# A change to a kernel

A Trainium2 kernel in raw Bass. Each change is traced through the code before it is run; then its result is given, and at the end why.

## The inputs

From the reference program:

~~~python
kernel_name = 'mk_audio_tower_d1_tok_audfeat1024_r4_018d99'
~~~

The reference program's inputs, by name, type and shape:

~~~text
x: float32 [64, 125, 64]
L0_tok_w_temporal: float32 [64, 1, 32]
L0_tok_w_proj: float32 [256, 64]
L0_tok_b_proj: float32 [256]
L0_tok_ln_gamma: float32 [256]
L0_tok_ln_beta: float32 [256]
L0_attn_W_qkv: float32 [16, 256, 48]
L0_attn_W_out: float32 [16, 16, 256]
L0_ffn_gate_w: float32 [256, 8]
L0_ffn_Wu: float32 [8, 256, 64]
L0_ffn_Wv: float32 [8, 256, 64]
L0_ffn_Wo: float32 [8, 64, 256]
~~~

## The kernel

This version passes the check below. Parts that the changes do not touch are left out, as marked.

~~~python
from contextlib import ExitStack
import concourse.bass as bass
from concourse import mybir
B, T, C = 64, 125, 64
S, D = 24, 256
NH, HD = 16, 16
E, R = 8, 64
TAPS, STRIDE, GPAD = 32, 4, 4
EPS = 1e-5
G = 4
BG = B // G
TOK = BG * S
NJ = TOK // 128
SG = S // NJ
Q4 = BG // 4
NF = E * R // 128
NP = 4 + NJ
T4 = 4
SPAN = STRIDE * T4 * (S // T4 - 1)
K_DVE, K_ACT = 4, 3
K_POOL = 8 - K_DVE - K_ACT
PAD = 8
# ... lines 23 to 25 left out
ALU = mybir.AluOpType
ACT = mybir.ActivationFunctionType
X = mybir.AxisListType.X
def build(nc, x_in, band_in, taps_in, wproj_in, gamma_in, beta_in, wqkv_in, wout_in, gate_in, wup_in, wdown_in,
          constf_in, constb_in, out, v_scratch, o_scratch):
    with ExitStack() as ctx:
        def sb(name, shape, dt=F32):
            return ctx.enter_context(nc.sbuf_tensor(name, shape, dt))
        def sem(name):
            return ctx.enter_context(nc.semaphore(name))
        bank = [ctx.enter_context(nc.psum_tensor(f"bank{i}", [128, 512], F32)) for i in range(8)]
# ... lines 37 to 40 left out
        wproj = sb("wproj", [C + 1, D])
# ... lines 42 to 45 left out
        gate = sb("gate", [128, 2, E])
        wup = sb("wup", [128, 2, 2 * E * R])
        wdown = sb("wdown", [128, NF, D])
# ... lines 49 to 55 left out
        ones = sb("ones", [128, 128])
        neghalf = sb("neghalf", [128, NJ])
        toep = sb("toep", [T, C, S])
        y_b = sb("y_b", [B, C, S])
        yT = sb("yT", [C + 1, G, NJ, SG, BG])
        wsum = sb("wsum", [128, D])
        h_raw = sb("h_raw", [128, NJ, D])
        h_cent = sb("h_cent", [128, NJ, D])
        hres = sb("hres", [128, G * NJ, D])
        z1 = sb("z1", [128, NJ, D])
        zT = sb("zT", [128, 2, TOK])
        stats = [sb(f"stats{i}", [128, NJ, 6]) for i in range(3)]
        meanvar = [sb(f"meanvar{i}", [128, NJ, 2]) for i in range(3)]
# ... lines 69 to 83 left out
        z2 = sb("z2", [128, NJ, D])
        z2T = sb("z2T", [128, 2, TOK])
        logitT = sb("logitT", [E, TOK])
        logits = sb("logits", [128, NJ, E])
# ... lines 88 to 101 left out
        sT = sb("sT", [128, NF, TOK])
        out_sb = sb("out_sb", [128, NJ, D])
# ... lines 104 to 115 left out
        pe_proj, pe_h, pe_zT = sem("pe_proj"), sem("pe_h"), sem("pe_zT")
        pe_z2T, pe_logit, pe_logits = sem("pe_z2T"), sem("pe_logit"), sem("pe_logits")
        pe_up, pe_score, pe_wbc = sem("pe_up"), sem("pe_score"), sem("pe_wbc")
        pe_pT, pe_o, pe_y = sem("pe_pT"), sem("pe_o"), sem("pe_y")
        act_toep, act_yb, act_yT, act_wsum = sem("act_toep"), sem("act_yb"), sem("act_yT"), sem("act_wsum")
        act_kexp, act_wexp = sem("act_kexp"), sem("act_wexp")
        act_proj, act_h, act_zT = sem("act_proj"), sem("act_h"), sem("act_zT")
        act_z2T, act_logit, act_egap = sem("act_z2T"), sem("act_logit"), sem("act_egap")
        act_tanh, act_exp, act_pT = sem("act_tanh"), sem("act_exp"), sem("act_pT")
        dve_ones, dve_taps = sem("dve_ones"), sem("dve_taps")
        dve_toep, dve_yb, dve_yT, dve_kexp = sem("dve_toep"), sem("dve_yb"), sem("dve_yT"), sem("dve_kexp")
        dve_cent, dve_h1 = sem("dve_cent"), sem("dve_h1")
        dve_stats = [sem(f"dve_stats{i}") for i in range(3)]
        dve_mv = [sem(f"dve_mv{i}") for i in range(3)]
        dve_z1, dve_rw, dve_h2, dve_z2 = sem("dve_z1"), sem("dve_rw"), sem("dve_h2"), sem("dve_z2")
        dve_logits, dve_top, dve_topi, dve_topf = sem("dve_logits"), sem("dve_top"), sem("dve_topi"), sem("dve_topf")
# ... lines 132 to 134 left out
        dve_max, dve_sub, dve_sum, dve_rsum, dve_o, dve_y = (
            sem("dve_max"), sem("dve_sub"), sem("dve_sum"), sem("dve_rsum"), sem("dve_o"), sem("dve_y"))
        pool_zero, pool_kexp = sem("pool_zero"), sem("pool_kexp")
        pool_var = [sem(f"pool_var{i}") for i in range(3)]
        pool_rstd = [sem(f"pool_rstd{i}") for i in range(3)]
        N_ZERO = 3
        def y_rows(k, m):
            rows = bank[YT_BANK[k]][0:C, m * NJ * B:(m + 1) * NJ * B]
            return (yT[0:C, :, :, 2 * k + m, :].rearrange("c g j b -> c j g b"),
                    rows.rearrange("c (j g b) -> c j g b", j=NJ, g=G))
        YT_BANK = [0, 1, 2, 5]
        block = ctx.enter_context(nc.Block())
        @block.sync
        def _(sp):
            for k in range(T4):
                sp.dma_start(taps_rep[k * TAPS:(k + 1) * TAPS, :], taps_in).then_inc(ld_small, 16)
            sp.dma_start(band[:, :], band_in).then_inc(ld_small, 16)
            for i in range(4):
                q = C // 8
                sp.dma_start(x_sb[:, i * q:(i + 1) * q, :, :], x_in[:, i * q:(i + 1) * q, :, :]
                             ).then_inc(ld_x[i], 16)
            sp.dma_start(wup[:, :, :], wup_in.rearrange("(c p) n -> p c n", p=128)).then_inc(ld_ffn, 16)
            sp.dma_start(wdown[:, :, :], wdown_in.rearrange("(c p) n -> p c n", p=128)).then_inc(ld_ffn, 16)
            sp.dma_start(gate[:, :, :], gate_in.rearrange("(c p) n -> p c n", p=128)).then_inc(ld_ffn, 16)
            def attend(g):
                sp.wait_ge(act_proj, NP * (g + 1))
                if g >= 1:
                    sp.wait_ge(v_loaded, 64 * g)
                sp.dma_start(v_scratch.rearrange("j p d -> p j d"), v_sb[:, :, :]).then_inc(v_stored, 16)
                sp.wait_ge(v_stored, 16 * (g + 1))
                sp.wait_ge(pool_zero, N_ZERO)
                if g >= 1:
                    sp.wait_ge(pe_o, Q4 * g)
                rows = v_scratch.rearrange("j p d -> (j p) d").rearrange("(b k) (n c) -> k b n c", k=S, n=4)
                for n in range(4):
                    sp.dma_start(vdiag[n * S:(n + 1) * S, :, n, :, :].rearrange("k b g h -> k b (g h)"),
                                 rows[:, :, n, :]).then_inc(v_loaded, 16)
                for u in range(Q4):
                    sp.wait_ge(dve_o, Q4 * g + u + 1)
                    if g >= 1 and u == 0:
                        sp.wait_ge(r_loaded, 16 * SG * g)
                    sp.dma_start(o_scratch[u], o_sb[:, u, :, :].rearrange("p h n -> p (h n)")).then_inc(o_stored, 16)
                sp.wait_ge(o_stored, 64 * (g + 1))
                if g >= 1:
                    sp.wait_ge(dve_rw, g)
                for k in range(SG):
                    src = bass.AP(tensor=o_scratch.tensor, offset=o_scratch.offset + k * NJ * NH,
                                  ap=[[32 * D, BG], [S * NH, D // NH], [1, NJ * NH]])
                    sp.dma_start(r_sb[k * BG:(k + 1) * BG, :, :, :].rearrange("p d j n -> p d (j n)"), src
                                 ).then_inc(r_loaded, 16)
            def store(c):
                sp.wait_ge(dve_y, NJ * (c + 1))
                dst = out[c * BG:(c + 1) * BG].rearrange("b (s j) d -> s b (j d)", j=NJ)
                sp.dma_start(dst, out_sb[:, :, :].rearrange("p j d -> p (j d)")).then_inc(out_stored, 16)
            for i in range(G + 1):
                if i < G:
                    attend(i)
                if i >= 1:
                    store(i - 1)
            sp.wait_ge(out_stored, 16 * G)
        @block.gpsimd
        def _(pool):
            pool.memset(vdiag[:, :, :, :, :], 0.0).then_inc(pool_zero, 1)
            pool.memset(qT[:, :, TOK:TOK + PAD], 0.0).then_inc(pool_zero, 1)
            pool.memset(neghalf[:, :], -0.5).then_inc(pool_zero, 1)
            pool.wait_ge(pool_zero, N_ZERO)
            pool.wait_ge(ld_const, 32)
            def rsqrt(k, n):
                pool.wait_ge(dve_mv[k], NJ * (n + 1))
                pool.tensor_scalar(vareps[k][:, :], meanvar[k][:, :, 1], EPS, None, ALU.add).then_inc(pool_var[k], 1)
                pool.wait_ge(pool_var[k], n + 1)
                pool.tensor_tensor(rstd[k][:, :], vareps[k][:, :], neghalf[:, :], ALU.pow).then_inc(pool_rstd[k], 1)
            def expand_keys(g, half):
                pool.wait_ge(act_proj, NP * g + half + 1)
                if g >= 1 and half == 0:
                    pool.wait_ge(pe_score, Q4 * g)
                for n in range(K_DVE + K_ACT, 8):
                    pool.tensor_scalar(kexp[:, half, n, :], kT[:, half, :], headsel[:, n:n + 1], None, ALU.mult
                                       ).then_inc(pool_kexp, 1)
            rsqrt(0, 0)
            rsqrt(1, 0)
            for i in range(G + 1):
                if i >= 1:
                    rsqrt(2, i - 1)
                if i < G:
                    expand_keys(i, 0)
                    expand_keys(i, 1)
                if i + 1 < G:
                    rsqrt(0, i + 1)
                    rsqrt(1, i + 1)
        @block.scalar
        def _(act):
            act.dma_start(constf[:, :], constf_in).then_inc(ld_const, 16)
            act.dma_start(constb[:, :], constb_in).then_inc(ld_const, 16)
            act.dma_start(wproj[:, :], wproj_in).then_inc(ld_front, 16)
            act.dma_start(gamma[:, :], gamma_in.partition_broadcast(128)).then_inc(ld_front, 16)
            act.dma_start(beta[:, :], beta_in.partition_broadcast(128)).then_inc(ld_front, 16)
# ... lines 232 to 241 left out
            for k in range(0, 4, 2):
                act.wait_ge(pe_yT, k + 1)
                for m in range(2):
                    act.copy(*y_rows(k, m)).then_inc(act_yT, 1)
            def copy_wsum():
                act.wait_ge(pe_wsum, 1)
                act.copy(wsum[:, :], bank[5][:, 0:D]).then_inc(act_wsum, 1)
            NJ1 = NP - 3
            def project(g):
                for k in range(NP):
                    act.wait_ge(pe_proj, NP * g + k + 1)
                    p = bank[k % 2]
                    if k < 2:
                        if g >= 1 and k == 0:
                            act.wait_ge(pool_kexp, 2 * K_POOL * g)
                            act.wait_ge(dve_kexp, 2 * K_DVE * g)
                        ins = act.copy(kT[:, k, :], p[:, 0:TOK])
                    elif k < 4:
                        if g >= 1:
                            act.wait_ge(pe_score, Q4 * g)
                        ins = act.mul(qT[:, k - 2, 0:TOK], p[:, 0:TOK], HD ** -0.5)
                    else:
                        if g >= 1:
                            act.wait_ge(v_stored, 16 * g)
                        ins = act.copy(v_sb[:, k - 4, :], p[:, 0:D])
                    ins.then_inc(act_proj, 1)
                    if k >= 3:
                        act.wait_ge(ld_const, 32)
                        act.wait_ge(act_proj, NP * g + 2)
                        for m in range(2 * K_ACT * (k - 3) // NJ1, 2 * K_ACT * (k - 2) // NJ1):
                            half, n = m // K_ACT, K_DVE + m % K_ACT
                            act.activation(kexp[:, half, n, :], kT[:, half, :], ACT.Copy,
                                           scale=headsel[:, n:n + 1]).then_inc(act_kexp, 1)
            def front_h(n):
                for j in range(NJ):
                    act.wait_ge(pe_h, NJ * n + j + 1)
                    if n >= 1:
                        act.wait_ge(dve_cent, NJ * n)
                    act.copy(h_raw[:, j, :], bank[6 + j % 2][:, 0:D]).then_inc(act_h, 1)
            def front_zT(n):
                if n >= 1:
                    act.wait_ge(pe_proj, NP * n)
                for k in range(2):
                    act.wait_ge(pe_zT, 2 * n + k + 1)
                    act.copy(zT[:, k, 0:TOK].rearrange("p (b s j) -> p j s b", b=BG, j=NJ),
                             bank[7 - k][:, 0:TOK].rearrange("p (j s b) -> p j s b", j=NJ, s=SG)
                             ).then_inc(act_zT, 1)
            def feed_z2T(c):
                for k in range(2):
                    act.wait_ge(pe_z2T, 2 * c + k + 1)
                    if c >= 1:
                        act.wait_ge(pe_up, 8 * c)
                    act.copy(z2T[:, k, :], bank[7 - k][:, 0:TOK]).then_inc(act_z2T, 1)
                act.wait_ge(pe_logit, c + 1)
                act.copy(logitT[:, :], bank[7][0:E, 0:TOK]).then_inc(act_logit, 1)
            def tanh(c, j):
                act.wait_ge(pe_up, 8 * c + 2 * j + 1)
                if j >= 2:
                    act.wait_ge(dve_up, 8 * c + 2 * j - 3)
                act.activation(th[:, j % 2, :], bank[0][:, 0:TOK], ACT.Tanh, scale=0.5).then_inc(act_tanh, 1)
            def exp_gap(c):
                act.wait_ge(dve_gap, c + 1)
                act.activation(egap[:, :], gap[:, :], ACT.Exp).then_inc(act_egap, 1)
            def expand_weights(c):
                act.wait_ge(dve_wt, c + 1)
                if c >= 1:
                    act.wait_ge(pe_wbc, NF * c)
                act.copy(wexp[:, :, :, :], wt[:, :, :].unsqueeze(3).to_broadcast([128, NJ, E, R])
                         ).then_inc(act_wexp, 1)
            def exp_scores(g, u):
                act.wait_ge(dve_sub, Q4 * g + u + 1)
                act.activation(probs[:, u, :], probs[:, u, :], ACT.Exp).then_inc(act_exp, 1)
            def evac_pT(g, u):
                act.wait_ge(pe_pT, Q4 * g + u + 1)
                if g >= 1 and u == 0:
                    act.wait_ge(pe_o, Q4 * g)
                act.copy(pT[:, u, :, :], bank[4][0:4 * S, :].rearrange("p (n q) -> p n q", n=4)
                         ).then_inc(act_pT, 1)
            front_h(0)
            front_zT(0)
            for i in range(G + 1):
                attend, feed = i < G, i >= 1
                if attend:
                    project(i)
                if i == 0:
                    copy_wsum()
                if i + 1 < G:
                    front_h(i + 1)
                if attend:
                    exp_scores(i, 0)
                if feed:
                    feed_z2T(i - 1)
                if attend:
                    exp_scores(i, 1)
                if feed:
                    tanh(i - 1, 0)
                if attend:
                    evac_pT(i, 0)
                    exp_scores(i, 2)
                if feed:
                    exp_gap(i - 1)
                    tanh(i - 1, 1)
                if attend:
                    evac_pT(i, 1)
                    exp_scores(i, 3)
                if feed:
                    tanh(i - 1, 2)
                if attend:
                    evac_pT(i, 2)
                    evac_pT(i, 3)
                if feed:
                    expand_weights(i - 1)
                    tanh(i - 1, 3)
                if i + 1 < G:
                    front_zT(i + 1)
        @block.vector
        def _(dve):
            dve.memset(taps[:, :, :], 0.0).then_inc(dve_ones, 1)
            dve.memset(ones[:, :], 1.0).then_inc(dve_ones, 1)
            dve.memset(yT[C:C + 1, :, :, :, :], 1.0).then_inc(dve_ones, 1)
            dve.wait_ge(ld_small, 16 * (1 + T4))
            dve.wait_ge(dve_ones, 1)
# ... lines 364 to 372 left out
            for k in range(1, 4, 2):
                dve.wait_ge(pe_yT, k + 1)
                for m in range(2):
                    dve.tensor_copy(*y_rows(k, m)).then_inc(dve_yT, 1)
            def layer_stats(k, n, src):
                for j in range(NJ):
                    dve.bn_stats(stats[k][:, j, :], src(j)).then_inc(dve_stats[k], 1)
                for j in range(NJ):
                    dve.wait_ge(dve_stats[k], NJ * n + j + 1)
                    dve.bn_aggr(meanvar[k][:, j, :], stats[k][:, j, :]).then_inc(dve_mv[k], 1)
            def normalise(k, n, dst, src, done):
                dve.wait_ge(pool_rstd[k], n + 1)
                for j in range(NJ):
                    dve.tensor_scalar(dst(j), src(j), meanvar[k][:, j, 0:1], rstd[k][:, j:j + 1],
                                      ALU.subtract, ALU.mult).then_inc(done, 1)
            def front_stats(n):
                dve.wait_ge(act_h, NJ * (n + 1))
                layer_stats(0, n, lambda j: h_raw[:, j, :])
                dve.wait_ge(dve_mv[0], NJ * (n + 1))
                for j in range(NJ):
                    dve.scalar_tensor_tensor(out=h_cent[:, j, :], in0=h_raw[:, j, :], scalar=meanvar[0][:, j, 0:1],
                                             in1=gamma[:, :], op0=ALU.subtract, op1=ALU.mult).then_inc(dve_cent, 1)
            def front_affine(n):
                dve.wait_ge(pool_rstd[0], n + 1)
                dve.wait_ge(dve_cent, NJ * (n + 1))
                for j in range(NJ):
                    dve.scalar_tensor_tensor(out=hres[:, NJ * n + j, :], in0=h_cent[:, j, :],
                                             scalar=rstd[0][:, j:j + 1], in1=beta[:, :], op0=ALU.mult, op1=ALU.add
                                             ).then_inc(dve_h1, 1)
                dve.wait_ge(dve_h1, NJ * (n + 1))
                layer_stats(1, n, lambda j: hres[:, NJ * n + j, :])
            def front_norm2(n):
                if n >= 1:
                    dve.wait_ge(pe_zT, 2 * n)
                normalise(1, n, lambda j: z1[:, j, :], lambda j: hres[:, NJ * n + j, :], dve_z1)
            def expand_keys(g):
                for half in range(2):
                    dve.wait_ge(act_proj, NP * g + half + 1)
                    if g >= 1 and half == 0:
                        dve.wait_ge(pe_score, Q4 * g)
                    for n in range(K_DVE):
                        dve.tensor_scalar(kexp[:, half, n, :], kT[:, half, :], headsel[:, n:n + 1], None, ALU.mult
                                          ).then_inc(dve_kexp, 1)
            def feed_residual(c):
                dve.wait_ge(r_loaded, 16 * SG * (c + 1))
                dve.tensor_tensor(rw[:, :, :].rearrange("p j (n d) -> p j n d", n=NH),
                                  r_sb[:, :, :, :].rearrange("p d j n -> p j n d"),
                                  wsum[:, :].rearrange("p (n d) -> p n d", n=NH).unsqueeze(1)
                                  .to_broadcast([128, NJ, NH, D // NH]), ALU.mult).then_inc(dve_rw, 1)
                dve.wait_ge(dve_rw, c + 1)
                h = hres[:, NJ * c:NJ * c + NJ, :]
                dve.tensor_tensor(h, h, rw[:, :, :], ALU.add).then_inc(dve_h2, 1)
                dve.wait_ge(dve_h2, c + 1)
                layer_stats(2, c, lambda j: hres[:, NJ * c + j, :])
            def feed_norm(c):
                if c >= 1:
                    dve.wait_ge(pe_z2T, 2 * c)
                normalise(2, c, lambda j: z2[:, j, :], lambda j: hres[:, NJ * c + j, :], dve_z2)
            def feed_gate(c):
                dve.wait_ge(pe_logits, c + 1)
                dve.tensor_copy(logits[:, :, :], bank[6][:, 0:NJ * E].rearrange("p (j e) -> p j e", j=NJ)
                                ).then_inc(dve_logits, 1)
                dve.wait_ge(dve_logits, c + 1)
                for j in range(NJ):
                    dve.max(top[:, j, :], logits[:, j, :]).then_inc(dve_top, 1)
                dve.wait_ge(dve_top, NJ * (c + 1))
                dve.tensor_tensor(gap[:, :], top[:, :, 1], top[:, :, 0], ALU.subtract).then_inc(dve_gap, 1)
                for j in range(NJ):
                    dve.max_index(topi[:, j, :], top[:, j, :], logits[:, j, :]).then_inc(dve_topi, 1)
                dve.wait_ge(dve_topi, NJ * (c + 1))
                dve.tensor_copy(topf[:, :, :], topi[:, :, :]).then_inc(dve_topf, 1)
            def feed_weights(c):
                dve.wait_ge(act_egap, c + 1)
                dve.tensor_scalar(egap1[:, :], egap[:, :], 1.0, 2.0, ALU.add, ALU.mult).then_inc(dve_e1, 1)
                dve.wait_ge(dve_e1, c + 1)
                dve.reciprocal(w_first[:, :], egap1[:, :]).then_inc(dve_w1, 1)
                dve.wait_ge(dve_w1, c + 1)
                dve.tensor_tensor(w_second[:, :], egap[:, :], w_first[:, :], ALU.mult).then_inc(dve_w2, 1)
                dve.wait_ge(dve_topf, c + 1)
                dve.wait_ge(dve_w2, c + 1)
                for j in range(NJ):
                    dve.tensor_scalar(wa[:, j, :], iota, topf[:, j, 0:1], w_first[:, j:j + 1],
                                      ALU.is_equal, ALU.mult).then_inc(dve_wab, 1)
                    dve.tensor_scalar(wb[:, j, :], iota, topf[:, j, 1:2], w_second[:, j:j + 1],
                                      ALU.is_equal, ALU.mult).then_inc(dve_wab, 1)
                dve.wait_ge(dve_wab, 2 * NJ * (c + 1))
                if c >= 1:
                    dve.wait_ge(act_wexp, c)
                dve.tensor_tensor(wt[:, :, :], wa[:, :, :], wb[:, :, :], ALU.add).then_inc(dve_wt, 1)
            def feed_gated(c, j):
                dve.wait_ge(act_tanh, NF * c + j + 1)
                dve.scalar_tensor_tensor(out=ug[:, j % 2, :], in0=th[:, j % 2, :], scalar=1.0,
                                         in1=bank[0][:, 0:TOK], op0=ALU.add, op1=ALU.mult).then_inc(dve_up, 1)
                dve.wait_ge(dve_up, 8 * c + 2 * j + 1)
                dve.wait_ge(pe_up, 8 * c + 2 * j + 2)
                if c >= 1:
                    dve.wait_ge(pe_y, NJ * c)
                dve.tensor_tensor(sT[:, j, :], ug[:, j % 2, :], bank[1][:, 0:TOK], ALU.mult).then_inc(dve_up, 1)
            def feed_scale(c, j):
                dve.wait_ge(pe_wbc, NF * c + j + 1)
                dve.wait_ge(dve_up, 8 * c + 2 * j + 2)
                dve.tensor_tensor(sT[:, j, :], sT[:, j, :], bank[2 + j % 2][:, 0:TOK], ALU.mult).then_inc(dve_s, 1)
            def feed_out(c):
                if c >= 1:
                    dve.wait_ge(out_stored, 16 * c)
                for j in range(NJ):
                    dve.wait_ge(pe_y, NJ * c + j + 1)
                    dve.tensor_tensor(out_sb[:, j, :], bank[7 - j % 2][:, 0:D], hres[:, NJ * c + j, :], ALU.add
                                      ).then_inc(dve_y, 1)
            def shift_scores(g, u):
                if g >= 1 and u == 0:
                    dve.wait_ge(pe_pT, Q4 * g)
                sc = bank[2 + u % 2][:, 0:NH * S].rearrange("p (n k) -> p n k", n=NH)
                dve.wait_ge(pe_score, Q4 * g + u + 1)
                dve.tensor_reduce(smax[:, u, :], sc, X, ALU.max).then_inc(dve_max, 1)
                dve.wait_ge(dve_max, Q4 * g + u + 1)
                dve.tensor_tensor(probs[:, u, :].rearrange("p (n k) -> p n k", n=NH), sc,
                                  smax[:, u, :].unsqueeze(2).to_broadcast([128, NH, S]), ALU.subtract
                                  ).then_inc(dve_sub, 1)
            def sum_probs(g, u):
                dve.wait_ge(act_exp, Q4 * g + u + 1)
                dve.tensor_reduce(ssum[:, u, :], probs[:, u, :].rearrange("p (n k) -> p n k", n=NH), X, ALU.add
                                  ).then_inc(dve_sum, 1)
                dve.wait_ge(dve_sum, Q4 * g + u + 1)
                dve.reciprocal(rsum[:, u, :], ssum[:, u, :]).then_inc(dve_rsum, 1)
            def scale_out(g, u):
                dve.wait_ge(dve_rsum, Q4 * g + u + 1)
                if g >= 1 and u == 0:
                    dve.wait_ge(o_stored, 64 * g)
                dve.wait_ge(pe_o, Q4 * g + u + 1)
                dve.tensor_tensor(o_sb[:, u, :, :].rearrange("p h n -> p n h"),
                                  bank[5][:, 0:D].rearrange("p (n h) -> p n h", n=NH),
                                  rsum[:, u, :].unsqueeze(2).to_broadcast([128, NH, HD]), ALU.mult
                                  ).then_inc(dve_o, 1)
            dve.wait_ge(ld_front, 80)
            front_stats(0)
# ... lines 509 to 511 left out
            for i in range(G + 1):
                attend, front, feed = i < G, i + 1 < G, i >= 1
                if i == 1:
                    dve.wait_ge(act_wsum, 1)
                if feed:
                    feed_residual(i - 1)
                if attend:
                    expand_keys(i)
                if feed:
                    feed_norm(i - 1)
                if front:
                    front_stats(i + 1)
                if attend:
                    shift_scores(i, 0)
                    shift_scores(i, 1)
                if feed:
                    feed_gated(i - 1, 0)
                if attend:
                    sum_probs(i, 0)
                    shift_scores(i, 2)
                if feed:
                    feed_gate(i - 1)
                    feed_gated(i - 1, 1)
                if attend:
                    scale_out(i, 0)
                    shift_scores(i, 3)
                if feed:
                    feed_weights(i - 1)
                if attend:
                    sum_probs(i, 1)
                if front:
                    front_affine(i + 1)
                if feed:
                    feed_gated(i - 1, 2)
                if attend:
                    scale_out(i, 1)
                    sum_probs(i, 2)
                    sum_probs(i, 3)
                    scale_out(i, 2)
                    scale_out(i, 3)
                if front:
                    front_norm2(i + 1)
                if feed:
                    feed_gated(i - 1, 3)
                    for j in range(NF):
                        feed_scale(i - 1, j)
                    feed_out(i - 1)
        @block.tensor
        def _(pe):
            mm = pe.matmul
            pe.wait_ge(ld_small, 16 * (1 + T4))
            pe.wait_ge(dve_taps, T4)
# ... lines 564 to 590 left out
            def sum_wout():
                for k in range(2):
                    last = mm(bank[5][:, 0:D], ones[:, :], wout[:, k, :], start=(k == 0), stop=(k == 1))
                last.then_inc(pe_wsum, 1)
            def front_h(n):
                if n == 0:
                    pe.wait_ge(act_yT, 4)
                    pe.wait_ge(dve_yT, 4)
                    pe.wait_ge(dve_ones, 3)
                for j in range(NJ):
                    if j == 2:
                        pe.wait_ge(act_h, NJ * n + 1)
                    elif n >= 3:
                        pe.wait_ge(dve_y, NJ * (n - 3) + 2 + j)
                    elif n >= 1:
                        pe.wait_ge(act_zT, 2 * n)
                    mm(bank[6 + j % 2][:, 0:D], yT[:, n, j, :, :].rearrange("c s b -> c (s b)"), wproj[:, :],
                       start=True, stop=True).then_inc(pe_h, 1)
            def front_zT(n):
                pe.wait_ge(dve_z1, NJ * (n + 1))
                pe.wait_ge(act_h, NJ * (n + 1))
                if n >= 2:
                    pe.wait_ge(act_logit, n - 1)
                    pe.wait_ge(dve_logits, n - 1)
                for k in range(2):
                    for j in range(NJ):
                        last = pe.transpose(bank[7 - k][:, 128 * j:128 * j + 128], z1[:, j, 128 * k:128 * k + 128],
                                            ident)
                    last.then_inc(pe_zT, 1)
            def project(g):
                pe.wait_ge(act_zT, 2 * (g + 1))
                for k in range(NP):
                    if k >= 2:
                        pe.wait_ge(act_proj, NP * g + k - 1)
                    elif g == 1:
                        pe.wait_ge(act_proj, NP * g - k)
                    elif g >= 2:
                        pe.wait_ge(dve_up, 8 * (g - 1) - 1 + k)
                    for d in range(2):
                        if k < 4:
                            last = mm(bank[k % 2][:, 0:TOK], wqkv[:, d, 128 * k:128 * k + 128], zT[:, d, :],
                                      start=(d == 0), stop=(d == 1))
                        else:
                            last = mm(bank[k % 2][:, 0:D], zT[:, d, (k - 4) * 128:(k - 3) * 128],
                                      wqkv[:, d, 2 * D:3 * D], start=(d == 0), stop=(d == 1))
                    last.then_inc(pe_proj, 1)
            def scores(g, u):
                if u == 0:
                    pe.wait_ge(dve_kexp, 2 * K_DVE * (g + 1))
                    pe.wait_ge(act_kexp, 2 * K_ACT * (g + 1))
                    pe.wait_ge(pool_kexp, 2 * K_POOL * (g + 1))
                    pe.wait_ge(pool_zero, N_ZERO)
                    pe.wait_ge(act_proj, NP * g + 4)
                if u >= 2:
                    pe.wait_ge(dve_sub, Q4 * g + u - 1)
                elif g >= 2:
                    pe.wait_ge(dve_s, NF * (g - 1) - 1 + u)
                elif g == 1:
                    pe.wait_ge(dve_sub, Q4 * (g - 1) + 3 + u)
                mm(bank[2 + u % 2][:, 0:NH * S], identb, causal, start=True, stop=True)
                for k in range(2):
                    for b4 in range(4):
                        b = 4 * u + b4
                        last = mm(bank[2 + u % 2][32 * b4:32 * b4 + 32, 192 * k:192 * k + 192],
                                  qT[:, k, b * S:b * S + 32], kexp[:, k, :, b * S:(b + 1) * S],
                                  start=False, stop=True, skip_group_check=True, tile_position=(0, 32 * b4))
                last.then_inc(pe_score, 1)
            def transpose_probs(g, u):
                pe.wait_ge(act_exp, Q4 * g + u + 1)
                if g >= 1 or u >= 1:
                    pe.wait_ge(act_pT, Q4 * g + u)
                for n in range(4):
                    last = pe.transpose(bank[4][0:4 * S, 128 * n:128 * n + 128],
                                        probs[:, u, 96 * n:96 * n + 96], ident)
                last.then_inc(pe_pT, 1)
            def attend_out(g, u):
                pe.wait_ge(act_pT, Q4 * g + u + 1)
                pe.wait_ge(v_loaded, 64 * (g + 1))
                if g >= 1 or u >= 1:
                    pe.wait_ge(dve_o, Q4 * g + u)
                else:
                    pe.wait_ge(act_wsum, 1)
                for n in range(4):
                    for b4 in range(4):
                        last = mm(bank[5][32 * b4:32 * b4 + 32, 64 * n:64 * n + 64],
                                  pT[:, u, n, 32 * b4:32 * b4 + 32], vdiag[:, 4 * u + b4, :, n, :],
                                  start=True, stop=True, tile_position=(0, 32 * b4))
                last.then_inc(pe_o, 1)
            def feed_z2T(c):
                pe.wait_ge(dve_z2, NJ * (c + 1))
                if c + 2 < G:
                    pe.wait_ge(act_h, NJ * (c + 3))
                else:
                    pe.wait_ge(dve_y, NJ * c)
                for k in range(2):
                    for j in range(NJ):
                        last = pe.transpose(bank[7 - k][:, 128 * j:128 * j + 128], z2[:, j, 128 * k:128 * k + 128],
                                            ident)
                    last.then_inc(pe_z2T, 1)
                pe.wait_ge(act_z2T, 2 * (c + 1))
                for k in range(2):
                    last = mm(bank[7][0:E, 0:TOK], gate[:, k, :], z2T[:, k, :], start=(k == 0), stop=(k == 1))
                last.then_inc(pe_logit, 1)
            def feed_logits(c):
                pe.wait_ge(act_logit, c + 1)
                for j in range(NJ):
                    last = pe.transpose(bank[6][:, E * j:E * j + E], logitT[:, 128 * j:128 * j + 128],
                                        ident[0:E, 0:E])
                last.then_inc(pe_logits, 1)
            def feed_up(c, j):
                for m in range(2):
                    if j >= 1:
                        pe.wait_ge(dve_up, 8 * c + 2 * j + m - 1)
                    elif c + 1 < G:
                        pe.wait_ge(act_proj, NP * (c + 2) - m)
                    else:
                        pe.wait_ge(dve_up, 8 * c - 1 + m)
                    for k in range(2):
                        col = m * E * R + 128 * j
                        last = mm(bank[m][:, 0:TOK], wup[:, k, col:col + 128], z2T[:, k, :],
                                  start=(k == 0), stop=(k == 1))
                    last.then_inc(pe_up, 1)
            def feed_spread(c, j):
                pe.wait_ge(act_wexp, c + 1)
                if j >= 2:
                    pe.wait_ge(dve_s, NF * c + j - 1)
                elif c + 1 < G:
                    pe.wait_ge(dve_sub, Q4 * (c + 1) + 3 + j)
                else:
                    pe.wait_ge(dve_s, NF * c - 1 + j)
                for m in range(NJ):
                    last = pe.transpose(bank[2 + j % 2][:, 128 * m:128 * m + 128],
                                        wexp[:, m, 2 * j:2 * j + 2, :].rearrange("p e r -> p (e r)"), ident)
                last.then_inc(pe_wbc, 1)
            def feed_down(c):
                pe.wait_ge(dve_s, NF * (c + 1))
                for j in range(NJ):
                    if j == 2:
                        pe.wait_ge(dve_y, NJ * c + 1)
                    elif c + 2 < G:
                        pe.wait_ge(act_zT, 2 * (c + 2) + 1 + j)
                    for k in range(NF):
                        last = mm(bank[7 - j % 2][:, 0:D], sT[:, k, 128 * j:128 * j + 128], wdown[:, k, :],
                                  start=(k == 0), stop=(k == NF - 1))
                    last.then_inc(pe_y, 1)
            pe.wait_ge(ld_front, 80)
            front_h(0)
            sum_wout()
            front_zT(0)
            pe.wait_ge(ld_qkv, 16)
            for i in range(G + 1):
                attend, front, feed = i < G, i + 1 < G, i >= 1
                if attend:
                    project(i)
                if front:
                    front_h(i + 1)
                if attend:
                    scores(i, 0)
                    scores(i, 1)
                if i == 1:
                    pe.wait_ge(ld_ffn, 48)
                if feed:
                    feed_z2T(i - 1)
                    feed_up(i - 1, 0)
                if attend:
                    transpose_probs(i, 0)
                    scores(i, 2)
                if feed:
                    feed_logits(i - 1)
                    feed_up(i - 1, 1)
# ... lines 761 to 763 left out
                    scores(i, 3)
                if feed:
                    feed_up(i - 1, 2)
                if attend:
                    attend_out(i, 1)
                    transpose_probs(i, 2)
                    attend_out(i, 2)
                    transpose_probs(i, 3)
                    attend_out(i, 3)
                if feed:
                    feed_up(i - 1, 3)
                    for j in range(NF):
                        feed_spread(i - 1, j)
                if front:
                    front_zT(i + 1)
                if feed:
                    feed_down(i - 1)
def shape_constants(np):
    size = 2 * GPAD + 1
# ... lines 783 to 806 left out
def kernel(**inputs):
# ... lines 808 to 833 left out
    feed, args = {}, []
    for name, v in arrays.items():
        v = np.ascontiguousarray(v)
        feed[f"in_{name}"] = v
        args.append(nc.dram_tensor(f"in_{name}", v.shape, mb.dt.from_np(v.dtype), kind="ExternalInput").ap())
    args.append(nc.dram_tensor("out_0", (B, S, D), F32, kind="ExternalOutput").ap())
    args.append(nc.dram_tensor("v_scratch", (NJ, 128, D), F32).ap())
    args.append(nc.dram_tensor("o_scratch", (Q4, 128, D), F32).ap())
# ... lines 842 to 845 left out
~~~

## The check

Each version is built for the chip and then run in the instruction-level simulator with its race detector on. The run must end, and the outputs must be finite and agree with the reference within bounds. A version can fail by a data race, a semaphore race, a deadlock, NaN or inf, wrong values, a read of memory that it has not written, or a refusal by the build. The simulator fills memory that was never written with NaN and refuses most reads of bytes that still belong to an earlier tile. The race detector takes semaphore waits and drains, with what follows from them, as order. Queue order serves between TensorE's matmuls and transposes, except in the row-tile case below; on another engine it does not order a compute instruction's write after an earlier compute instruction's read, whatever the distance. It also counts as data races, when nothing orders them, two engines on one PSUM bank and 32-partition quadrant, reads included; two matmuls from different row tiles of one tiling mode into one bank and quadrant; and two Pool instructions in which different Q7 cores both read or both write the same 16 partitions, the cores being counted from each operand's start partition. A wait on an engine's compute instruction covers its earlier compute instructions. Most reads of SBUF or PSUM bytes last written under another tensor's name are refused, padding included.

## Change 1, to the kernel above

~~~diff
--- before.py
+++ after.py
@@ -59,7 +59,6 @@
         y_b = sb("y_b", [B, C, S])
         yT = sb("yT", [C + 1, G, NJ, SG, BG])
         wsum = sb("wsum", [128, D])
-        h_raw = sb("h_raw", [128, NJ, D])
         h_cent = sb("h_cent", [128, NJ, D])
         hres = sb("hres", [128, G * NJ, D])
         z1 = sb("z1", [128, NJ, D])
@@ -119,7 +118,7 @@
         pe_pT, pe_o, pe_y = sem("pe_pT"), sem("pe_o"), sem("pe_y")
         act_toep, act_yb, act_yT, act_wsum = sem("act_toep"), sem("act_yb"), sem("act_yT"), sem("act_wsum")
         act_kexp, act_wexp = sem("act_kexp"), sem("act_wexp")
-        act_proj, act_h, act_zT = sem("act_proj"), sem("act_h"), sem("act_zT")
+        act_proj, act_zT = sem("act_proj"), sem("act_zT")
         act_z2T, act_logit, act_egap = sem("act_z2T"), sem("act_logit"), sem("act_egap")
         act_tanh, act_exp, act_pT = sem("act_tanh"), sem("act_exp"), sem("act_pT")
         dve_ones, dve_taps = sem("dve_ones"), sem("dve_taps")
@@ -138,6 +137,8 @@
         pool_var = [sem(f"pool_var{i}") for i in range(3)]
         pool_rstd = [sem(f"pool_rstd{i}") for i in range(3)]
         N_ZERO = 3
+        def row_tile(j):
+            return bank[6 + j // 2][:, (j % 2) * D:(j % 2 + 1) * D]
         def y_rows(k, m):
             rows = bank[YT_BANK[k]][0:C, m * NJ * B:(m + 1) * NJ * B]
             return (yT[0:C, :, :, 2 * k + m, :].rearrange("c g j b -> c j g b"),
@@ -272,28 +273,23 @@
                             half, n = m // K_ACT, K_DVE + m % K_ACT
                             act.activation(kexp[:, half, n, :], kT[:, half, :], ACT.Copy,
                                            scale=headsel[:, n:n + 1]).then_inc(act_kexp, 1)
-            def front_h(n):
-                for j in range(NJ):
-                    act.wait_ge(pe_h, NJ * n + j + 1)
-                    if n >= 1:
-                        act.wait_ge(dve_cent, NJ * n)
-                    act.copy(h_raw[:, j, :], bank[6 + j % 2][:, 0:D]).then_inc(act_h, 1)
             def front_zT(n):
                 if n >= 1:
                     act.wait_ge(pe_proj, NP * n)
                 for k in range(2):
                     act.wait_ge(pe_zT, 2 * n + k + 1)
                     act.copy(zT[:, k, 0:TOK].rearrange("p (b s j) -> p j s b", b=BG, j=NJ),
-                             bank[7 - k][:, 0:TOK].rearrange("p (j s b) -> p j s b", j=NJ, s=SG)
+                             bank[4 + k][:, 0:TOK].rearrange("p (j s b) -> p j s b", j=NJ, s=SG)
                              ).then_inc(act_zT, 1)
             def feed_z2T(c):
                 for k in range(2):
                     act.wait_ge(pe_z2T, 2 * c + k + 1)
                     if c >= 1:
                         act.wait_ge(pe_up, 8 * c)
-                    act.copy(z2T[:, k, :], bank[7 - k][:, 0:TOK]).then_inc(act_z2T, 1)
+                    act.copy(z2T[:, k, :], bank[4 + k][:, 0:TOK]).then_inc(act_z2T, 1)
+            def feed_logit(c):
                 act.wait_ge(pe_logit, c + 1)
-                act.copy(logitT[:, :], bank[7][0:E, 0:TOK]).then_inc(act_logit, 1)
+                act.copy(logitT[:, :], bank[5][0:E, 0:TOK]).then_inc(act_logit, 1)
             def tanh(c, j):
                 act.wait_ge(pe_up, 8 * c + 2 * j + 1)
                 if j >= 2:
@@ -317,30 +313,28 @@
                     act.wait_ge(pe_o, Q4 * g)
                 act.copy(pT[:, u, :, :], bank[4][0:4 * S, :].rearrange("p (n q) -> p n q", n=4)
                          ).then_inc(act_pT, 1)
-            front_h(0)
+            copy_wsum()
             front_zT(0)
             for i in range(G + 1):
                 attend, feed = i < G, i >= 1
                 if attend:
                     project(i)
-                if i == 0:
-                    copy_wsum()
-                if i + 1 < G:
-                    front_h(i + 1)
                 if attend:
                     exp_scores(i, 0)
                 if feed:
                     feed_z2T(i - 1)
-                if attend:
+                    if attend:
+                        exp_scores(i, 1)
+                    feed_logit(i - 1)
+                    tanh(i - 1, 0)
+                elif attend:
                     exp_scores(i, 1)
-                if feed:
-                    tanh(i - 1, 0)
                 if attend:
                     evac_pT(i, 0)
                     exp_scores(i, 2)
                 if feed:
+                    tanh(i - 1, 1)
                     exp_gap(i - 1)
-                    tanh(i - 1, 1)
                 if attend:
                     evac_pT(i, 1)
                     exp_scores(i, 3)
@@ -348,10 +342,11 @@
                     tanh(i - 1, 2)
                 if attend:
                     evac_pT(i, 2)
-                    evac_pT(i, 3)
                 if feed:
                     expand_weights(i - 1)
                     tanh(i - 1, 3)
+                if attend:
+                    evac_pT(i, 3)
                 if i + 1 < G:
                     front_zT(i + 1)
         @block.vector
@@ -386,11 +381,11 @@
                     dve.tensor_scalar(dst(j), src(j), meanvar[k][:, j, 0:1], rstd[k][:, j:j + 1],
                                       ALU.subtract, ALU.mult).then_inc(done, 1)
             def front_stats(n):
-                dve.wait_ge(act_h, NJ * (n + 1))
-                layer_stats(0, n, lambda j: h_raw[:, j, :])
+                dve.wait_ge(pe_h, NJ * (n + 1))
+                layer_stats(0, n, row_tile)
                 dve.wait_ge(dve_mv[0], NJ * (n + 1))
                 for j in range(NJ):
-                    dve.scalar_tensor_tensor(out=h_cent[:, j, :], in0=h_raw[:, j, :], scalar=meanvar[0][:, j, 0:1],
+                    dve.scalar_tensor_tensor(out=h_cent[:, j, :], in0=row_tile(j), scalar=meanvar[0][:, j, 0:1],
                                              in1=gamma[:, :], op0=ALU.subtract, op1=ALU.mult).then_inc(dve_cent, 1)
             def front_affine(n):
                 dve.wait_ge(pool_rstd[0], n + 1)
@@ -430,7 +425,7 @@
                 normalise(2, c, lambda j: z2[:, j, :], lambda j: hres[:, NJ * c + j, :], dve_z2)
             def feed_gate(c):
                 dve.wait_ge(pe_logits, c + 1)
-                dve.tensor_copy(logits[:, :, :], bank[6][:, 0:NJ * E].rearrange("p (j e) -> p j e", j=NJ)
+                dve.tensor_copy(logits[:, :, :], bank[5][:, 0:NJ * E].rearrange("p (j e) -> p j e", j=NJ)
                                 ).then_inc(dve_logits, 1)
                 dve.wait_ge(dve_logits, c + 1)
                 for j in range(NJ):
@@ -477,7 +472,7 @@
                     dve.wait_ge(out_stored, 16 * c)
                 for j in range(NJ):
                     dve.wait_ge(pe_y, NJ * c + j + 1)
-                    dve.tensor_tensor(out_sb[:, j, :], bank[7 - j % 2][:, 0:D], hres[:, NJ * c + j, :], ALU.add
+                    dve.tensor_tensor(out_sb[:, j, :], row_tile(j), hres[:, NJ * c + j, :], ALU.add
                                       ).then_inc(dve_y, 1)
             def shift_scores(g, u):
                 if g >= 1 and u == 0:
@@ -519,11 +514,11 @@
                     expand_keys(i)
                 if feed:
                     feed_norm(i - 1)
+                if attend:
+                    shift_scores(i, 0)
+                    shift_scores(i, 1)
                 if front:
                     front_stats(i + 1)
-                if attend:
-                    shift_scores(i, 0)
-                    shift_scores(i, 1)
                 if feed:
                     feed_gated(i - 1, 0)
                 if attend:
@@ -537,24 +532,28 @@
                     shift_scores(i, 3)
                 if feed:
                     feed_weights(i - 1)
+                    feed_gated(i - 1, 2)
                 if attend:
                     sum_probs(i, 1)
+                    scale_out(i, 1)
                 if front:
                     front_affine(i + 1)
                 if feed:
-                    feed_gated(i - 1, 2)
-                if attend:
-                    scale_out(i, 1)
+                    feed_gated(i - 1, 3)
+                if attend:
                     sum_probs(i, 2)
+                    scale_out(i, 2)
                     sum_probs(i, 3)
-                    scale_out(i, 2)
-                    scale_out(i, 3)
                 if front:
                     front_norm2(i + 1)
                 if feed:
-                    feed_gated(i - 1, 3)
-                    for j in range(NF):
-                        feed_scale(i - 1, j)
+                    feed_scale(i - 1, 0)
+                    feed_scale(i - 1, 1)
+                if attend:
+                    scale_out(i, 3)
+                if feed:
+                    feed_scale(i - 1, 2)
+                    feed_scale(i - 1, 3)
                     feed_out(i - 1)
         @block.tensor
         def _(pe):
@@ -597,29 +596,28 @@
                     pe.wait_ge(act_yT, 4)
                     pe.wait_ge(dve_yT, 4)
                     pe.wait_ge(dve_ones, 3)
-                for j in range(NJ):
-                    if j == 2:
-                        pe.wait_ge(act_h, NJ * n + 1)
-                    elif n >= 3:
-                        pe.wait_ge(dve_y, NJ * (n - 3) + 2 + j)
-                    elif n >= 1:
-                        pe.wait_ge(act_zT, 2 * n)
-                    mm(bank[6 + j % 2][:, 0:D], yT[:, n, j, :, :].rearrange("c s b -> c (s b)"), wproj[:, :],
+                if n >= 3:
+                    pe.wait_ge(dve_y, NJ * (n - 2))
+                elif n >= 1:
+                    pe.wait_ge(dve_cent, NJ * n)
+                for j in range(NJ):
+                    mm(row_tile(j), yT[:, n, j, :, :].rearrange("c s b -> c (s b)"), wproj[:, :],
                        start=True, stop=True).then_inc(pe_h, 1)
             def front_zT(n):
                 pe.wait_ge(dve_z1, NJ * (n + 1))
-                pe.wait_ge(act_h, NJ * (n + 1))
-                if n >= 2:
-                    pe.wait_ge(act_logit, n - 1)
-                    pe.wait_ge(dve_logits, n - 1)
+                if n >= 1:
+                    pe.wait_ge(act_pT, Q4 * n)
+                    pe.wait_ge(dve_o, Q4 * n)
+                else:
+                    pe.wait_ge(act_wsum, 1)
                 for k in range(2):
                     for j in range(NJ):
-                        last = pe.transpose(bank[7 - k][:, 128 * j:128 * j + 128], z1[:, j, 128 * k:128 * k + 128],
+                        last = pe.transpose(bank[4 + k][:, 128 * j:128 * j + 128], z1[:, j, 128 * k:128 * k + 128],
                                             ident)
                     last.then_inc(pe_zT, 1)
-            def project(g):
+            def project(g, parts):
                 pe.wait_ge(act_zT, 2 * (g + 1))
-                for k in range(NP):
+                for k in parts:
                     if k >= 2:
                         pe.wait_ge(act_proj, NP * g + k - 1)
                     elif g == 1:
@@ -657,8 +655,12 @@
                 last.then_inc(pe_score, 1)
             def transpose_probs(g, u):
                 pe.wait_ge(act_exp, Q4 * g + u + 1)
-                if g >= 1 or u >= 1:
+                if u >= 1:
                     pe.wait_ge(act_pT, Q4 * g + u)
+                elif g >= 1:
+                    pe.wait_ge(act_z2T, 2 * g)
+                else:
+                    pe.wait_ge(act_zT, 2)
                 for n in range(4):
                     last = pe.transpose(bank[4][0:4 * S, 128 * n:128 * n + 128],
                                         probs[:, u, 96 * n:96 * n + 96], ident)
@@ -666,10 +668,12 @@
             def attend_out(g, u):
                 pe.wait_ge(act_pT, Q4 * g + u + 1)
                 pe.wait_ge(v_loaded, 64 * (g + 1))
-                if g >= 1 or u >= 1:
+                if u >= 1:
                     pe.wait_ge(dve_o, Q4 * g + u)
+                elif g >= 1:
+                    pe.wait_ge(dve_logits, g)
                 else:
-                    pe.wait_ge(act_wsum, 1)
+                    pe.wait_ge(act_zT, 2)
                 for n in range(4):
                     for b4 in range(4):
                         last = mm(bank[5][32 * b4:32 * b4 + 32, 64 * n:64 * n + 64],
@@ -678,23 +682,25 @@
                 last.then_inc(pe_o, 1)
             def feed_z2T(c):
                 pe.wait_ge(dve_z2, NJ * (c + 1))
-                if c + 2 < G:
-                    pe.wait_ge(act_h, NJ * (c + 3))
+                if c + 1 < G:
+                    pe.wait_ge(act_zT, 2 * (c + 2))
                 else:
-                    pe.wait_ge(dve_y, NJ * c)
+                    pe.wait_ge(act_pT, Q4 * G)
+                    pe.wait_ge(dve_o, Q4 * G)
                 for k in range(2):
                     for j in range(NJ):
-                        last = pe.transpose(bank[7 - k][:, 128 * j:128 * j + 128], z2[:, j, 128 * k:128 * k + 128],
+                        last = pe.transpose(bank[4 + k][:, 128 * j:128 * j + 128], z2[:, j, 128 * k:128 * k + 128],
                                             ident)
                     last.then_inc(pe_z2T, 1)
+            def feed_logit(c):
                 pe.wait_ge(act_z2T, 2 * (c + 1))
                 for k in range(2):
-                    last = mm(bank[7][0:E, 0:TOK], gate[:, k, :], z2T[:, k, :], start=(k == 0), stop=(k == 1))
+                    last = mm(bank[5][0:E, 0:TOK], gate[:, k, :], z2T[:, k, :], start=(k == 0), stop=(k == 1))
                 last.then_inc(pe_logit, 1)
             def feed_logits(c):
                 pe.wait_ge(act_logit, c + 1)
                 for j in range(NJ):
-                    last = pe.transpose(bank[6][:, E * j:E * j + E], logitT[:, 128 * j:128 * j + 128],
+                    last = pe.transpose(bank[5][:, E * j:E * j + E], logitT[:, 128 * j:128 * j + 128],
                                         ident[0:E, 0:E])
                 last.then_inc(pe_logits, 1)
             def feed_up(c, j):
@@ -724,13 +730,13 @@
                 last.then_inc(pe_wbc, 1)
             def feed_down(c):
                 pe.wait_ge(dve_s, NF * (c + 1))
-                for j in range(NJ):
-                    if j == 2:
-                        pe.wait_ge(dve_y, NJ * c + 1)
-                    elif c + 2 < G:
-                        pe.wait_ge(act_zT, 2 * (c + 2) + 1 + j)
+                if c + 2 < G:
+                    pe.wait_ge(dve_cent, NJ * (c + 3))
+                elif c >= 1:
+                    pe.wait_ge(dve_y, NJ * c)
+                for j in range(NJ):
                     for k in range(NF):
-                        last = mm(bank[7 - j % 2][:, 0:D], sT[:, k, 128 * j:128 * j + 128], wdown[:, k, :],
+                        last = mm(row_tile(j), sT[:, k, 128 * j:128 * j + 128], wdown[:, k, :],
                                   start=(k == 0), stop=(k == NF - 1))
                     last.then_inc(pe_y, 1)
             pe.wait_ge(ld_front, 80)
@@ -741,16 +747,20 @@
             for i in range(G + 1):
                 attend, front, feed = i < G, i + 1 < G, i >= 1
                 if attend:
-                    project(i)
+                    project(i, range(4))
                 if front:
                     front_h(i + 1)
                 if attend:
+                    project(i, range(4, NP))
                     scores(i, 0)
-                    scores(i, 1)
                 if i == 1:
                     pe.wait_ge(ld_ffn, 48)
                 if feed:
                     feed_z2T(i - 1)
+                if attend:
+                    scores(i, 1)
+                if feed:
+                    feed_logit(i - 1)
                     feed_up(i - 1, 0)
                 if attend:
                     transpose_probs(i, 0)
@@ -767,13 +777,19 @@
                 if attend:
                     attend_out(i, 1)
                     transpose_probs(i, 2)
+                if feed:
+                    feed_up(i - 1, 3)
+                if attend:
                     attend_out(i, 2)
                     transpose_probs(i, 3)
+                if feed:
+                    feed_spread(i - 1, 0)
+                    feed_spread(i - 1, 1)
+                if attend:
                     attend_out(i, 3)
                 if feed:
-                    feed_up(i - 1, 3)
-                    for j in range(NF):
-                        feed_spread(i - 1, j)
+                    feed_spread(i - 1, 2)
+                    feed_spread(i - 1, 3)
                 if front:
                     front_zT(i + 1)
                 if feed:
~~~

### Trace

1. Constants: NJ=3, NP=7, Q4=4, NF=4, G=4, TOK=384, D=256. Hunks in order:
- `h_raw` and `act_h` removed.
- `row_tile(j)` added: j=0 is bank6[:,0:256], j=1 is bank6[:,256:512], j=2 is bank7[:,0:256].
- ACT: `front_h` removed; the zT and z2T copies read bank[4+k]; `feed_logit` split off, reading bank5.
- ACT order: `copy_wsum` first; `exp_scores`, `tanh`, `exp_gap`, `evac_pT(i,3)` moved.
- DVE: `front_stats` waits `pe_h` and reads `row_tile`; `feed_gate` reads bank5; `feed_out` reads `row_tile(j)`.
- DVE order changed.
- PE: `front_h` writes `row_tile`; `front_zT` writes bank[4+k]; `project` takes parts; new waits in `transpose_probs` and `attend_out`.
- PE: `feed_z2T` to bank[4+k]; `feed_logit` and `feed_logits` to bank5; `feed_down` to `row_tile`, waits hoisted out of the j loop.
- PE order changed.

2. Operands. `bn_stats` and the `scalar_tensor_tensor` read one fp32 PSUM tensor on VectorE; `gamma` and the scalar `meanvar` lie in SBUF. `feed_out` has one PSUM input. Each `row_tile` output is 256 fp32 columns inside one bank. All legal.

3. Written bits with two tiles in bank6. In `feed_down`, tile 0 runs k=0..3 to its end before tile 1 issues `start=True`. The Trainium skill ("PSUM — Partial Sum Buffer") states that the first matmul of a group clears the bits of the bank, not the data. Tile 0 is finished, so its values survive. In `front_h` each tile is a single matmul, same result.

4. `front_h` against `front_stats` in banks 6 and 7. DVE waits `pe_h >= NJ*(n+1)`, so all three matmuls are complete before any read. Before rewriting, PE waits as follows.
- n=1: `dve_cent >= 3`, after the last read of front_stats(0).
- n=2 (i=1): `dve_cent >= 6`; no `feed_down` has run yet.
- n=3 (i=2): `dve_y >= 3`, feed_out(0) complete, which follows front_stats(2) on DVE.

The removed ACT `front_h` carried waits on `pe_h` and `dve_cent` only for `h_raw`, which is gone. Closed by those waits.

5. Entry of `feed_down`. c=0: `dve_cent >= 9`, front_stats(2). c=1: `dve_cent >= 12`, front_stats(3), which comes after feed_out(0) on DVE. c=2: `dve_y >= 6`. c=3: `dve_y >= 9`. Earlier readers of banks 6 and 7 are covered on every trip.

6. Inside `feed_down` against `feed_out`. Does DVE read bank6 while PE still writes it?
- PE: for j in 0..2, four `mm(row_tile(j), ...)`, then `last.then_inc(pe_y, 1)`. No wait stands inside the loop any more.
- DVE: `dve.wait_ge(pe_y, NJ * c + j + 1)`, then `tensor_tensor(out_sb[:, j, :], row_tile(j), ...)`.
- c=0, j=0: DVE waits `pe_y >= 1`, met when tile 0's last matmul ends. It reads bank6[:,0:256] on all 128 partitions.
- PE then runs j=1: four matmuls into bank6[:,256:512], all 128 partitions. PE waits on no `dve_y` before them. DVE's read waits for `pe_y >= 1`, not `>= 2`.
- No other wait orders them: DVE's last PE waits are `pe_wbc >= 4` in feed_scale(0,3) and `pe_o >= 8` in scale_out(1,3), both increments issued before `feed_down(0)`. `out_stored` is not awaited for c=0.
- In the old code j=0 used bank7 and j=1 used bank6, and j=2 waited `dve_y >= NJ*c+1` before reusing bank7.

The same PSUM page states that two engines on one bank and quadrant collide even at different addresses, and the check counts this as a race. The VectorE read of tile 0 and the TensorE writes of tile 1 are unordered in bank6, on all four quadrants. The pair recurs at `pe_y` = 4, 7 and 10. The read of tile 1 after `pe_y >= 2` overlaps only bank7 writes and is safe.

7. Banks 4 and 5, prologue. `front_zT(0)` waits `act_wsum >= 1`; ACT now runs `copy_wsum` before `front_zT(0)`, and `sum_wout` precedes it on PE. The copy of bank4 at `pe_zT >= 1` overlaps only bank5 writes. Earlier use of banks 4 to 7 in PE lines 564 to 590 and the load of `wout` are left out; bank5's `YT_BANK` reader is covered by `dve_yT >= 4`.

8. Banks 4 and 5, loop.
- `front_zT(n)`: `act_pT >= 4n`, `dve_o >= 4n`, the last readers of group n-1.
- `feed_z2T(c)`: `act_zT >= 2(c+2)` (c=0: 4, front_zT(1) copied); c=3: `act_pT >= 16`, `dve_o >= 16`.
- `feed_logit(c)`: `act_z2T >= 2(c+1)` frees bank5.
- `feed_logits(c)`: `act_logit >= c+1` follows ACT's read of bank5.
- `transpose_probs(g,0)`: `act_z2T >= 2g` frees bank4.
- `attend_out(g,0)`: `dve_logits >= g` follows `feed_gate(g-1)`; its call lies in lines 761 to 763, left out.

Each write into these banks has its previous reader behind a semaphore.

9. Deadlock, trip i=0. PE: project(0,0..3), front_h(1) needing `dve_cent >= 3` from the prologue, project(0,4..6), scores. DVE: expand_keys, shift_scores(0,0..1), front_stats(1) with `pe_h >= 6` already issued. front_affine(1) needs rsqrt(0,1), which needs `dve_mv[0] >= 6`. front_zT(1) needs `dve_z1 >= 6` and `dve_o >= 4`, both reached in DVE's trip. No cycle.

10. Deadlock, trip i=1.
- PE feed_z2T(0) needs `dve_z2 >= 3` from feed_norm(0), which DVE issues before shift_scores; scores(1,1) follows and releases shift_scores(1,1).
- ACT exp_scores(1,0), feed_z2T, exp_scores(1,1) need `dve_sub` 5 and 6; `act_z2T >= 2` is posted before exp_scores(1,1), so PE feed_logit proceeds.
- feed_up(0,1) waits `dve_up` 1 and 2 from feed_gated(0,0), which needs tanh(0,0) after `pe_up >= 1`. Met.
- ACT tanh(0,1) precedes exp_gap(0); `pe_up >= 3` comes after feed_logits, and `dve_gap` comes from feed_gate. DVE feed_weights needs exp_gap only. Met.
- feed_gated(0,2) needs tanh(0,2), behind evac_pT(1,1) and exp_scores(1,3), the latter of which depends on shift_scores(1,3), earlier on DVE.
- feed_up(0,3) waits `dve_up` 5 and 6; feed_spread(0,0) waits `act_wexp >= 1`, posted after evac_pT(1,2). attend_out(1,3) waits evac_pT(1,3), after tanh(0,3). feed_spread(0,2..3) wait `dve_s` 1 and 2, issued before scale_out(1,3).

The chain completes. Trip i=4 has feed work only: feed_z2T(3) takes its else branch, met at the end of i=3.

11. Weighing. The bank 4 and 5 handovers close on their waits, the written bits do no harm, and no wait cycle appears in the traced trips. The unordered pair of step 6 exists on every schedule, since no semaphore links the read of `row_tile(0)` in feed_out(0) with the matmuls into `row_tile(1)` in feed_down(0). It is first met at the end of trip i=1. The forecast is a data race, a PSUM bank conflict on bank6 between VectorE and TensorE.

Verdict before the run: it fails with a data race (chance of passing: 4 in 100).

### Result

The version failed with a data race.

~~~text
PsumBankConflict: PSUM bank conflict (core 0): DVE READ(bank6) and the earlier PE WRITE(bank6) both use PSUM bank 6, partitions 0-31, and nothing orders them: the earlier instruction is PE instruction #494 and engine DVE is only synchronized with PE instructions through #490.
Prior Instruction I-1955 :  PE Matmult out=[dt.float32@bank6_set+256:[[512, 128], [1, 256]]] in=[dt.float32@wdown_set+768:[[1024, 128], [1, 256]], dt.float32@sT_set+1280:[[1536, 128], [1, 128]]] start_tensor_calc=False stop_tensor_calc=True tile_size=(128, 128) tile_position=(0, 0)  update:S[pe_y]++1
Current Instruction I-910 : DVE TensorTensor wait:S[pe_y]>=1 out=[dt.float32@out_sb_set:[[768, 128], [1, 256]]] in=[dt.float32@bank6_set:[[512, 128], [1, 256]], dt.float32@hres_set:[[3072, 128], [1, 256]]] op=AluOpType.add  update:S[dve_y]++1
~~~

## Trying a fix

Step 6 found this fault. The read waiting for `pe_y` >= 1 is `feed_out` on `row_tile(0)`; PE #494, writing `bank6_set+256`, ends `row_tile(1)` and raises `pe_y` to 2, while DVE is ordered only through #490. The first read must await the second tile's increment, at every `c`.

~~~diff
--- before.py
+++ after.py
@@ -472,5 +472,5 @@
                     dve.wait_ge(out_stored, 16 * c)
                 for j in range(NJ):
-                    dve.wait_ge(pe_y, NJ * c + j + 1)
+                    dve.wait_ge(pe_y, NJ * c + max(j + 1, 2))
                     dve.tensor_tensor(out_sb[:, j, :], row_tile(j), hres[:, NJ * c + j, :], ALU.add
                                       ).then_inc(dve_y, 1)
~~~

The waits become 3c+2, 3c+2 and 3c+3, so both bank6 reads follow #494 and its counterparts, and PE then writes only bank7. `feed_down` has no wait inside its loop, so the higher count brings no wait cycle. The other readers of `row_tile`, in `front_stats`, already await all three matmuls. A second fault could still hide behind this one, in later trips or in the lines left out, but the printed handovers close on their waits. Chance of passing: 90 in 100.

The patched version passed the check.

The run confirms that the named pair is now ordered and that no second fault shows in the simulator; the patched version was not run on a chip. The patch cures the fault: the read of tile 0 waits for the last matmul into bank6, with no order beyond that need. It gives up the overlap of that read with tile 1's matmuls, which shared the bank. The printed code shows no other place to mend.

## Why change 1 failed

The deciding rule is the check's, applied in the message: two engines on one bank and quadrant need an order, whatever the columns. In the kernel before the change, tiles 0 and 1 lay in different banks through `bank[7 - j % 2]`, and j=2 waited on `dve_y`.

A chip would be harmed when the accesses overlap: the Trainium skill ("PSUM — Partial Sum Buffer") reports a collision error and mostly wrong read data even for disjoint columns of one bank and quadrant (not run for this kernel).

The trace in hindsight. The forecast was right, and step 6 decided it. Step 6 says "DVE's last PE waits are `pe_wbc >= 4` in feed_scale(0,3) and `pe_o >= 8`"; the last two are `pe_wbc >= 3` and `pe_wbc >= 4`, since scale_out(1,3) precedes feed_scale(0,2); the finding stands. Steps 7 and 8 rested partly on left-out lines (prologue bank use, the `attend_out(g,0)` call); the patched version keeps those waits and passed, which settles them and steps 9 and 10 for the simulator only.

To carry over. When a change packs two matmul output tiles into one PSUM bank, check that another engine's read of the first tile is ordered against the matmuls of the second wherever both touch the same 32-partition quadrant: either the read waits for those matmuls, or they wait for the read. The count that marks the first tile as ready gives neither order.
